# A change to a kernel

A Trainium2 kernel in raw Bass. Each change is traced through the code before it is run; then its result is given, and at the end why.

## The inputs

From the reference program:

~~~python
kernel_name = 'mk_hybrid_d1_jaxref_r8_50ffb7'
~~~

The reference program's inputs, by name, type and shape:

~~~text
L0_attn_a_x: float32 [16, 256, 128]
L0_attn_a_Wq: float32 [128, 128]
L0_attn_a_Wk: float32 [128, 128]
L0_attn_a_Wv: float32 [128, 128]
L0_attn_a_Wo: float32 [128, 128]
L0_attn_a_bo: float32 [128]
L0_attn_a_rel_emb: float32 [32, 16]
L0_attn_b_Wq: float32 [128, 1024]
L0_attn_b_Wkv: float32 [128, 2048]
L0_attn_b_Wout: float32 [1024, 128]
L0_attn_b_bout: float32 [128]
L0_ffn_gate_w: float32 [16, 128]
L0_ffn_Wg: float32 [16, 256, 128]
L0_ffn_Wu: float32 [16, 256, 128]
L0_ffn_Wd: float32 [16, 128, 256]
L0_ffn_Ws_g: float32 [256, 128]
L0_ffn_Ws_u: float32 [256, 128]
L0_ffn_Ws_d: float32 [128, 256]
~~~

## The kernel

This version passes the check below. Parts that the changes do not touch are left out, as marked.

~~~python
import math
from contextlib import ExitStack, contextmanager
import numpy as np
import concourse.bass as bass
from concourse import mybir
F32 = mybir.dt.float32
F32R = mybir.dt.float32r
BF16 = mybir.dt.bfloat16
ALU = mybir.AluOpType
ACT = mybir.ActivationFunctionType
AX = mybir.AxisListType
NB = 16
N = 256
D = 128
# ... lines 15 to 19 left out
def semaphores(nc, tag, names):
    held = {n: nc.alloc_semaphore(tag + n) for n in names.split()}
# ... lines 22 to 24 left out
def need(eng, sem, value):
    if isinstance(value, int) and value <= 0:
        return
    eng.wait_ge(sem, value)
def values(eng, *terms):
    return [t if isinstance(t, int) else eng.snap(t) for t in terms]
def stats_tiles(nc, dve, chain, x, b, stat, mv, gate):
# ... lines 32 to 35 left out
    for half in range(NH):
        last = nc.vector.bn_aggr(mv[:, half, :], stat[:, half, :])
    return last
def rstd_tiles(nc, pool, mv, consts, rstd, added, count):
    two = lambda c: consts[:, c:c + 1].broadcast_to([128, NH])
    nc.gpsimd.tensor_tensor(rstd[:, 0, :], mv[:, :, 1], two(0), ALU.add).then_inc(added, 1)
    pool.wait_ge(added, count)
    return nc.gpsimd.tensor_tensor(rstd[:, 1, :], rstd[:, 0, :], two(1), ALU.pow)
def norm_tiles(nc, x, b, mv, rstd, xn):
    for half in range(NH):
        last = nc.vector.tensor_scalar(xn[:, half, :], x[:, 2 * b + half, :], mv[:, half, 0:1],
                                       rstd[:, 1, half:half + 1], ALU.subtract, ALU.mult)
    return last
class Chain:
# ... lines 50 to 54 left out
    def reach(self, n=None):
        self.eng.wait_ge(self.sem, self.base + (self.n if n is None else n))
    def close(self):
        assert self.n == self.links, (self.n, self.links)
def causal_attention(nc, ctx, x, ident, x_in, wq, wk, wv, wo, bo, rel_emb, buckets):
    H, DH = 16, 8
    GROUPS, GH = 4, 4
    SCALE = DH ** -0.5
    LT, LP, LN_ = 2, 4, 6
# ... lines 64 to 66 left out
    def sb(name, shape, dt=F32):
        return ctx.enter_context(nc.sbuf_tensor("a_" + name, shape, dt))
    def bank(name):
        return ctx.enter_context(nc.psum_tensor("a_" + name, [128, 512], F32))
# ... lines 71 to 77 left out
    stat, mv, rstd = sb("stat", [128, NH, 6]), sb("mv", [128, NH, 2]), sb("rstd", [128, 2, NH])
    gate, gate2, consts = sb("gate", [128, 1]), sb("gate2", [1, 1]), sb("consts", [128, 2])
    xn = sb("xn", [128, NH, D])
# ... lines 81 to 96 left out
    S, PT = [bank("S0"), bank("S1")], [bank("PT0"), bank("PT1")]
    OT, ON, QK, M = bank("OT"), bank("ON"), bank("QK"), bank("M")
    names = ("w_loaded rel_loaded hot_loaded x0_loaded x_loaded bo_loaded w_split dist_done dist_copied dist_stored "
             "bias_loaded v_cleared prep mv veps rstd sc mx ex tr ptv pta ot ots on o of ofs wo x_done xn_r xt xth xtl qk q1 rs q2 q3 kept "
             "packed v vs xb msk norm")
# ... lines 102 to 119 left out
    def _(sp):
        for n, w in enumerate((wq, wk, wv, wo)):
            sp.dma_start(w_in[:, n, :], w).then_inc(s["w_loaded"], 16)
# ... lines 123 to 135 left out
        def pack(b, par):
            for p, ready in ((0, "q1"), (1, "q2"), (2, "q3")):
                sp.wait_ge(s[ready], b + 1)
# ... lines 139 to 147 left out
        def iteration(b, par, attend, prep):
            if prep:
# ... lines 150 to 152 left out
    def _(pool):
# ... lines 154 to 162 left out
        def prep_r(b):
            pool.wait_ge(s["mv"], b + 1)
            rstd_tiles(nc, pool, mv, consts, rstd, s["veps"], b + 1).then_inc(s["rstd"], 1)
        def prep(b):
# ... lines 167 to 169 left out
            nc.gpsimd.tensor_tensor(part[2][:, :], rest[:, :], part[1][:, :], ALU.subtract).then_inc(s["q3"], 1)
            pool.wait_ge(s["bo_loaded"], 16)
            pool.wait_ge(s["xn_r"], b + 1)
            nc.gpsimd.tensor_tensor(x[:, bass.ds(2 * b, 2), :], x[:, bass.ds(2 * b, 2), :],
                                    bo_all[:, :].rearrange("p (a d) -> p a d", a=1).broadcast_to([128, NH, D]),
                                    ALU.add).then_inc(s["xb"], 1)
        prep_r(0)
        prep(0)
        def iteration(b, par, attend, pr):
            if pr:
                prep_r(b + 1)
                prep(b + 1)
        stepper(pool, iteration)
    @blk.tensor
    def _(pe):
# ... lines 185 to 188 left out
        def transpose_x(b):
# ... lines 190 to 193 left out
            for half in range(NH):
                last = nc.tensor.transpose(M[:, 128 * half:128 * half + 128], xn[:, half, :], ident[:, :])
            last.then_inc(s["xt"], 1)
        def project(b):
            pe.wait_ge(s["w_split"], 2)
            pe.wait_ge(s["xtl"], b + 1)
            need(pe, s["rs"], b)
            for side in range(2):
                out = QK[:, N * side:N * side + N]
                nc.tensor.matmul(out, w_hi[:, side, :], xt_hi[:, :], start=True, stop=False)
                nc.tensor.matmul(out, w_hi[:, side, :], xt_lo[:, :], start=False, stop=False)
                last = nc.tensor.matmul(out, w_lo[:, side, :], xt_hi[:, :], start=False, stop=True)
            last.then_inc(s["qk"], 1)
            for half in range(NH):
                out, cols = M[:, D * half:D * half + D], slice(128 * half, 128 * half + 128)
                nc.tensor.matmul(out, xt_hi[:, cols], w_hi[:, 2, :], start=True, stop=False)
                nc.tensor.matmul(out, xt_lo[:, cols], w_hi[:, 2, :], start=False, stop=False)
                last = nc.tensor.matmul(out, xt_hi[:, cols], w_lo[:, 2, :], start=False, stop=True)
            last.then_inc(s["v"], 1)
        def scores(b, par, h):
            if h == 0:
                pe.wait_ge(s["packed"], 16 * NDMA * (b + 1))
            need(pe, s["mx"], H * b + h - 1)
            q, k = qk_pack[0][par][:, h, :], qk_pack[1][par][:, h, :]
            nc.tensor.matmul(S[h % 2][:, 0:128], q[:, 0:128], k[:, 0:128], start=True, stop=True)
            nc.tensor.matmul(S[h % 2][:, 128:384], q[:, 128:256], k[:, :], start=True, stop=True).then_inc(s["sc"], 1)
# ... lines 220 to 235 left out
        def attend_v(b, par, j):
            pe.wait_ge(s["pta"], N_EV_ACT * b + j + 1)
            pe.wait_ge(s["ptv"], (H - N_EV_ACT) * b + 3 * j + 3)
            if j == 0:
                pe.wait_ge(s["vs"], b + 1)
            need(pe, s["ots"], GROUPS * b + j)
            for kt, cols, src in ((0, slice(0, 256), slice(0, 256)), (1, slice(128, 256), slice(256, 384))):
# ... lines 243 to 254 left out
        def turn_back(b, free_of):
            pe.wait_ge(s["o"], GROUPS * (b + 1))
            need(pe, s["vs"], free_of)
# ... lines 258 to 267 left out
        project(0)
        def iteration(b, par, attend, prep):
            for step in range(H if attend else 12):
                if attend:
                    scores(b, par, step)
                n, h = lagged(b, step, LT)
                if real(n) and (attend or step < LT):
# ... lines 275 to 281 left out
                if step == 3 and prep:
                    transpose_x(b + 1)
                if step == 5 and prep:
                    project(b + 1)
                if step == 9 and real(b - 1):
                    turn_back(b - 1, b + 2 if prep else 0)
# ... lines 288 to 291 left out
    def _(act):
        def prep_a(b):
            act.wait_ge(s["xt"], b + 1)
            need(act, s["v"], b)
            nc.scalar.copy(xt_hi[:, :], M[:, 0:N]).then_inc(s["xth"], 1)
        def prep_b(b):
            act.wait_ge(s["qk"], b + 1)
            need(act, s["kept"], 96 * b)
            nc.scalar.copy(part[0][:, :], QK[:, :]).then_inc(s["q1"], 1)
        def prep_c(b, par):
# ... lines 302 to 305 left out
            nc.scalar.copy(v_pad[par][:, :, :, 0:DH],
                           M[:, 0:NH * D].rearrange("p (t h r) -> p t h r", t=NH, r=DH)).then_inc(s["vs"], 1)
        def prep_d(b):
            act.wait_ge(s["rs"], b + 1)
            nc.scalar.copy(part[1][:, :], rest[:, :]).then_inc(s["q2"], 1)
        def exps(b, h):
            act.wait_ge(s["mx"], H * b + h + 1)
            nc.scalar.activation(prob[h % 4][:, 0:128], prob[h % 4][:, 0:128], ACT.Exp, bias=shift[:, h % 4, 0:1], scale=-1.0)
            nc.scalar.activation(prob[h % 4][:, 128:384], prob[h % 4][:, 128:384], ACT.Exp, bias=shift[:, h % 4, 1:2],
                                 scale=-1.0).then_inc(s["ex"], 1)
        def copy_p(b, h):
# ... lines 317 to 321 left out
            nc.scalar.copy(prob_t[h % 8][:, :], PT[h % 2][:, 0:384]).then_inc(s["pta"], 1)
        def copy_o(b, j):
            act.wait_ge(s["ot"], GROUPS * b + j + 1)
            need(act, s["on"], GROUPS * b + j)
            nc.scalar.copy(o_t[:, :], OT[:, 0:N]).then_inc(s["ots"], 1)
# ... lines 327 to 330 left out
        def iteration(b, par, attend, prep):
            for step in range(H if attend else 12):
                if attend:
                    exps(b, step)
                n, h = lagged(b, step, LT)
                if ev_act(h) and real(n) and (attend or step < LT):
# ... lines 337 to 340 left out
                if prep:
# ... lines 342 to 349 left out
                if step == 9 and real(b - 1):
                    act.wait_ge(s["of"], b)
                    nc.scalar.copy(of_t[:, :], M[:, 0:N]).then_inc(s["ofs"], 1)
        stepper(act, iteration)
    @blk.vector
    def _(dve):
        dve.wait_ge(s["w_loaded"], 64)
        nc.vector.tensor_copy(w_hi[:, :, :], w_in[:, 0:3, :]).then_inc(s["w_split"], 1)
        dve.wait_ge(s["w_split"], 1)
        nc.vector.tensor_tensor(w_lo[:, :, :], w_in[:, 0:3, :], w_hi[:, :, :].bitcast(F32), ALU.subtract).then_inc(s["w_split"], 1)
# ... lines 360 to 362 left out
        def prep_a(b):
            chain = Chain(dve, s["prep"], 3, b)
            need(dve, s["xb"], b)
            stats_tiles(nc, dve, chain, x, b, stat, mv, gate).then_inc(s["mv"], 1)
            chain.close()
        def prep_n(b):
            dve.wait_ge(s["rstd"], b + 1)
            need(dve, s["xt"], b)
            norm_tiles(nc, x, b, mv, rstd, xn).then_inc(s["xn_r"], 1)
        def prep_b(b):
            dve.wait_ge(s["xth"], b + 1)
            nc.vector.tensor_tensor(xt_lo[:, :], M[:, 0:N], xt_hi[:, :].bitcast(F32), ALU.subtract).then_inc(s["xtl"], 1)
        def prep_c(b):
            dve.wait_ge(s["q1"], b + 1)
            need(dve, s["q3"], b)
            nc.vector.tensor_tensor(rest[:, :], QK[:, :], part[0][:, :], ALU.subtract).then_inc(s["rs"], 1)
        def copy_and_bias(b, h, cb, ch, attend, copy):
            if attend:
                dve.wait_ge(s["sc"], H * b + h + 1)
                need(dve, s["tr"], H * b + h - 3)
            if copy:
# ... lines 384 to 391 left out
            if attend:
                nc.vector.tensor_tensor_reduce(out=prob[h % 4][:, 0:128], in0=S[h % 2][:, 0:128], in1=bias[:, h, 128:256],
                                               scale=-SCALE, scalar=BIG, op0=ALU.add, op1=ALU.min,
                                               accum_out=shift[:, h % 4, 0:1])
                nc.vector.tensor_tensor_reduce(out=prob[h % 4][:, 128:384], in0=S[h % 2][:, 128:384], in1=bias[:, h, :],
                                               scale=-SCALE, scalar=BIG, op0=ALU.add, op1=ALU.min,
                                               accum_out=shift[:, h % 4, 1:2]).then_inc(s["mx"], 1)
        def normalise(b, j):
            dve.wait_ge(s["on"], GROUPS * b + j + 1)
            turned = ON[:, 0:NH * 128].rearrange("p (t g r) -> p t g r", t=NH, g=GH)
            nc.vector.reciprocal(r_sum[:, :, :], turned[:, :, :, DH]).then_inc(s["norm"], 1)
# ... lines 403 to 405 left out
            nc.vector.tensor_tensor(
                o[:, :, GH * DH * j:GH * DH * (j + 1)].rearrange("p t (g r) -> p t g r", g=GH), turned[:, :, :, 0:DH],
# ... lines 408 to 415 left out
        def iteration(b, par, attend, prep):
            for step in range(H if attend else 12):
                n, h = lagged(b, step, LT)
                copy_and_bias(b, step, n, h, attend, not ev_act(h) and real(n) and (attend or step < LT))
# ... lines 420 to 422 left out
                if prep:
# ... lines 424 to 431 left out
                if step == 11 and real(b - 1):
                    dve.wait_ge(s["wo"], b)
                    dve.wait_ge(s["xb"], b)
                    tiles = bass.ds(2 * (b - 1), 2)
                    nc.vector.tensor_tensor(x[:, tiles, :], x[:, tiles, :], M[:, 0:N].rearrange("p (t d) -> p t d", t=NH),
                                            ALU.add).then_inc(s["x_done"], 1)
# ... lines 438 to 446 left out
def within(b, count):
    return not isinstance(b, int) or 0 <= b < count
def expert_choice_ffn(nc, tag, x, ident, gate_w, wg, wu, wd, ws_g, ws_u, ws_d, slots):
    E, F, CAP = 16, 256, 32
# ... lines 451 to 455 left out
    NG = NB // BG
    with ExitStack() as ctx:
        def sb(name, shape, dt=F32):
            return ctx.enter_context(nc.sbuf_tensor(tag + name, shape, dt))
# ... lines 460 to 469 left out
        with ExitStack() as mid:
            eo_all = mid.enter_context(nc.sbuf_tensor(tag + "eo_all", [128, NB, NJ, D], F32))
            with ExitStack() as sub:
                xg_hi = sub.enter_context(nc.sbuf_tensor(tag + "xg_hi", [128, E, NB, CAP], F32R))
# ... lines 474 to 480 left out
def normalise_and_share(nc, tag, ctx, x, ident, gate_w, ws_g, ws_u, ws_d, slots, logits, xn_all, slot, E, F, FT, CAP):
    sb = lambda name, shape, dt=F32: ctx.enter_context(nc.sbuf_tensor(tag + name, shape, dt))
    bank = lambda name: ctx.enter_context(nc.psum_tensor(tag + name, [128, 512], F32))
    C = 2 * F + E
# ... lines 485 to 487 left out
    stat, mv, rstd = sb("stat", [128, NH, 6]), sb("mv", [128, 2, NH, 2]), sb("rstd", [128, 2, 2, NH])
    xn = [sb(f"xn{u}", [128, NH, D]) for u in range(2)]
# ... lines 490 to 494 left out
    L, Y = bank("L"), bank("Y")
    names = "w_loaded d_loaded split ready mv veps rstd prep xn kept xt xth xtl gu lg lgc gel hid y xadd"
# ... lines 497 to 500 left out
    def _(sp):
        for src, at in ((ws_g, 0), (ws_u, F), (gate_w, 2 * F)):
            sp.dma_start(w_in[:, at:at + src.shape[1]], src).then_inc(s["w_loaded"], 16)
# ... lines 504 to 506 left out
    def _(pool):
        nc.gpsimd.memset(consts[:, 0:1], EPS)
        nc.gpsimd.memset(consts[:, 1:2], -0.5).then_inc(s["ready"], 1)
        pool.wait_ge(s["ready"], 1)
        def iteration(it, par):
            if within(it, NB):
                pool.wait_ge(s["mv"], it + 1)
                need(pool, s["xn"], it - 1)
                rstd_tiles(nc, pool, mv[:, par], consts, rstd[:, par], s["veps"], it + 1).then_inc(s["rstd"], 1)
            b = it - 1
            if within(b, NB):
                pool.wait_ge(s["xn"], b + 1)
                nc.gpsimd.tensor_copy(xn_all[:, bass.ds(2 * b, NH), :], xn[1 - par][:, :, :]).then_inc(s["kept"], 1)
# ... lines 520 to 522 left out
    def _(dve):
        dve.wait_ge(s["w_loaded"], 48)
        dve.wait_ge(s["split"], 1)
        nc.vector.tensor_tensor(w_lo[:, :], w_in[:, :], w_hi[:, :].bitcast(F32), ALU.subtract).then_inc(s["split"], 1)
        def iteration(it, par):
            b = it - 2
            if within(b, NB):
                dve.wait_ge(s["xth"], b + 1)
                need(dve, s["lg"], b - 1)
                nc.vector.tensor_tensor(xt_lo[par][:, :], XT[par][:, 0:N], xt_hi[par][:, :].bitcast(F32),
                                        ALU.subtract).then_inc(s["xtl"], 1)
            b = it - 4
            if within(b, NB):
                dve.wait_ge(s["y"], b + 1)
                nc.vector.tensor_tensor(x[:, bass.ds(2 * b, NH), :], x[:, bass.ds(2 * b, NH), :],
                                        Y[:, 0:N].rearrange("p (t d) -> p t d", t=NH), ALU.add).then_inc(s["xadd"], 1)
            b = it - 3
            if within(b, NB):
# ... lines 541 to 545 left out
            if within(b, NB):
                dve.wait_ge(s["rstd"], b + 1)
                need(dve, s["xt"], b - 1)
                need(dve, s["kept"], b - 1)
                norm_tiles(nc, x, b, mv[:, 1 - par], rstd[:, 1 - par], xn[1 - par]).then_inc(s["xn"], 1)
            if within(it, NB):
                chain = Chain(dve, s["prep"], 3, it)
                stats_tiles(nc, dve, chain, x, it, stat, mv[:, par], gate).then_inc(s["mv"], 1)
# ... lines 554 to 556 left out
    def _(act):
        act.wait_ge(s["w_loaded"], 48)
        nc.scalar.copy(w_hi[:, :], w_in[:, :]).then_inc(s["split"], 1)
        def iteration(it, par):
            b = it - 1
            if within(b, NB):
                act.wait_ge(s["xt"], b + 1)
                need(act, s["lg"], b - 1)
                nc.scalar.copy(xt_hi[1 - par][:, :], XT[1 - par][:, 0:N]).then_inc(s["xth"], 1)
            b = it - 2
            if within(b, NB):
# ... lines 568 to 572 left out
                nc.scalar.copy(logits[:, :, bass.ds(b, 1), :].rearrange("p t a e -> p t (a e)"),
# ... lines 574 to 576 left out
    def _(pe):
        pe.wait_ge(s["d_loaded"], 32)
        pe.wait_ge(s["split"], 2)
        def iteration(it, par):
            b = it - 1
            if within(b, NB):
                pe.wait_ge(s["xn"], b + 1)
                need(pe, s["xtl"], b - 1)
                for half in range(NH):
                    last = nc.tensor.transpose(XT[1 - par][:, 128 * half:128 * half + 128], xn[1 - par][:, half, :],
                                               ident[:, :])
                last.then_inc(s["xt"], 1)
            b = it - 2
            if within(b, NB):
                pe.wait_ge(s["xtl"], b + 1)
                need(pe, s["hid"], b - 1)
                for bank_, at in ((G[par], 0), (U[par], F)):
                    for t in range(FT):
                        out, cols = bank_[:, N * t:N * t + N], slice(at + 128 * t, at + 128 * t + 128)
# ... lines 596 to 600 left out
                for half in range(NH):
                    out, rows, cols = L[:, E * half:E * half + E], slice(128 * half, 128 * half + 128), slice(2 * F, C)
                    nc.tensor.matmul(out, xt_hi[par][:, rows], w_hi[:, cols], start=True, stop=False)
                    nc.tensor.matmul(out, xt_lo[par][:, rows], w_hi[:, cols], start=False, stop=False)
                    last = nc.tensor.matmul(out, xt_hi[par][:, rows], w_lo[:, cols], start=False, stop=True)
                last.then_inc(s["lg"], 1)
            b = it - 3
            if within(b, NB):
# ... lines 609 to 616 left out
def route(nc, tag, ctx, ident, logits, weight, place, E, CAP, BG, NG):
    sb = lambda name, shape, dt=F32: ctx.enter_context(nc.sbuf_tensor(tag + name, shape, dt))
# ... lines 619 to 623 left out
    W = [ctx.enter_context(nc.psum_tensor(tag + f"W{g}", [128, 512], F32)) for g in range(NG)]
    P = [ctx.enter_context(nc.psum_tensor(tag + f"P{g}", [128, 512], F32)) for g in range(NG)]
    s = ctx.enter_context(semaphores(nc, tag, "low exped link weighed turned back"))
# ... lines 627 to 634 left out
    def _(pe):
        pe.wait_ge(s["weighed"], 1)
        for g in range(NG):
            for half in range(NH):
                tiles = weight[:, half, BG * g:BG * (g + 1), :].rearrange("p b e -> p (b e)")
                last = nc.tensor.transpose(W[g][:, 128 * half:128 * half + 128], tiles, ident[:, :])
            last.then_inc(s["turned"], 1)
        for g in range(NG):
# ... lines 643 to 646 left out
            last.then_inc(s["turned"], 1)
    @blk.vector
    def _(dve):
# ... lines 650 to 655 left out
        nc.vector.tensor_tensor(low[:, :, :], flat(logits), over(top[:, :]), ALU.subtract).then_inc(s["low"], 1)
        nc.vector.memset(ones[:, :], 1.0)
        dve.wait_ge(s["exped"], 1)
        link(nc.vector.tensor_reduce(total[:, 0, :], low[:, :, :], AX.X, ALU.add))
        link(nc.vector.reciprocal(total[:, 1, :], total[:, 0, :]))
        nc.vector.tensor_tensor(flat(weight), low[:, :, :], over(total[:, 1, :]), ALU.mult).then_inc(s["weighed"], 1)
        for g in range(NG):
            dve.wait_ge(s["turned"], g + 1)
            last = nc.vector.tensor_copy(left[0][:, g, :], W[g][:, 0:N])
# ... lines 665 to 673 left out
        for g in range(NG):
            last = nc.vector.tensor_tensor_scan(count[:, g, :], ones[:, :], chosen[:, g, :], 0.0, ALU.mult, ALU.add)
# ... lines 676 to 678 left out
        for g in range(NG):
            dve.wait_ge(s["turned"], NG + g + 1)
# ... lines 681 to 687 left out
def gather(nc, tag, ctx, xn_all, place, slot, xg_hi, xg_lo, E, CAP):
    sb = lambda name, shape, dt=F32: ctx.enter_context(nc.sbuf_tensor(tag + name, shape, dt))
    bank = lambda name: ctx.enter_context(nc.psum_tensor(tag + name, [128, 512], F32))
# ... lines 691 to 694 left out
    s = ctx.enter_context(semaphores(nc, tag, "hi lo hot got outh outl"))
# ... lines 696 to 698 left out
    def _(pool):
        def iteration(it, par):
            if within(it, NB):
                pool.wait_ge(s["hi"], it + 1)
                need(pool, s["got"], it - 1)
                nc.gpsimd.tensor_tensor(xs_lo[par][:, :, :], xn_all[:, bass.ds(2 * it, NH), :],
                                        xs_hi[par][:, :, :].bitcast(F32), ALU.subtract).then_inc(s["lo"], 1)
        pipelined(pool, iteration, NB, DEPTH, LEAD)
    @blk.scalar
    def _(act):
        def iteration(it, par):
            if within(it, NB):
                need(act, s["got"], it - 1)
                nc.scalar.copy(xs_hi[par][:, :, :], xn_all[:, bass.ds(2 * it, NH), :]).then_inc(s["hi"], 1)
            b = it - 1
            if within(b, NB):
                act.wait_ge(s["got"], b + 1)
                nc.scalar.copy(xg_hi[:, :, bass.ds(b, 1), :].rearrange("p e a c -> p e (a c)"),
# ... lines 717 to 719 left out
    def _(dve):
        def iteration(it, par):
            if within(it, NB):
# ... lines 723 to 727 left out
            if within(b, NB):
# ... lines 729 to 733 left out
    def _(pe):
        def iteration(it, par):
            if within(it, NB):
# ... lines 737 to 746 left out
def experts(nc, tag, ctx, xg_hi, xg_lo, wg, wu, wd, eo_all, E, F, FT, CAP):
    S = NB * CAP
    ST = S // 128
    UNROLL = 4
    sb = lambda name, shape, dt=F32: ctx.enter_context(nc.sbuf_tensor(tag + name, shape, dt))
    bank = lambda name: ctx.enter_context(nc.psum_tensor(tag + name, [128, 512], F32))
# ... lines 753 to 756 left out
    act_g = sb("act_g", [128, FT, S])
    hid = [sb(f"hid{u}", [128, FT, S]) for u in range(2)]
# ... lines 759 to 806 left out
    def _(act):
        def iteration(e, u, i):
            if within(e, E):
                act.wait_ge(s[f"w_in{u % 2}"], 32 * half_count(e, u, i))
                need(act, s["gu"], FT * (e - 1))
                nc.scalar.copy(w_hi[u % 2][:, :, :], w_in[u % 2][:, :, :]).then_inc(s["w_hi"], 1)
            e, u = e - 1, (u - 1) % UNROLL
            if within(e, E):
# ... lines 815 to 820 left out
    def _(pool):
        def iteration(e, u, i):
            if within(e, E):
                pool.wait_ge(s["w_hi"], e + 1)
                nc.gpsimd.tensor_tensor(w_lo[u % 2][:, :, :], w_in[u % 2][:, :, :], w_hi[u % 2][:, :, :].bitcast(F32),
                                        ALU.subtract).then_inc(s["w_lo"], 1)
# ... lines 827 to 847 left out
    def _(pe):
# ... lines 849 to 857 left out
        def iteration(e, u, i):
            if within(e, E):
                pe.wait_ge(s["w_lo"], e + 1)
                hi = xg_hi[:, bass.ds(e, 1), :, :].rearrange("p a b c -> p (a b c)")
                lo = xg_lo[:, bass.ds(e, 1), :, :].rearrange("p a b c -> p (a b c)")
                for t in range(FT):
                    need(pe, s["hid"], FT * (e - 1) + t + 1)
                    for k, bank_ in enumerate((G[t], U[t])):
                        cols = slice(128 * t, 128 * t + 128)
                        nc.tensor.matmul(bank_[:, :], w_hi[u % 2][:, k, cols], hi, start=True, stop=False)
                        nc.tensor.matmul(bank_[:, :], w_hi[u % 2][:, k, cols], lo, start=False, stop=False)
                        last = nc.tensor.matmul(bank_[:, :], w_lo[u % 2][:, k, cols], hi, start=False, stop=True)
# ... lines 870 to 873 left out
def combine(nc, tag, ctx, x, ident, place, weight, slot, eo_all, E, CAP, NJ):
    sb = lambda name, shape, dt=F32: ctx.enter_context(nc.sbuf_tensor(tag + name, shape, dt))
    bank = lambda name: ctx.enter_context(nc.psum_tensor(tag + name, [128, 512], F32))
# ... lines 877 to 885 left out
    def _(pool):
        def iteration(it, par):
            if within(it, NB):
# ... lines 889 to 894 left out
    def _(dve):
        def iteration(it, par):
            if within(it, NB):
# ... lines 898 to 902 left out
            if within(b, NB):
# ... lines 904 to 907 left out
            if within(b, NB):
                dve.wait_ge(s["y"], b + 1)
                nc.vector.tensor_tensor(x[:, bass.ds(2 * b, NH), :], x[:, bass.ds(2 * b, NH), :],
                                        Y[par][:, 0:N].rearrange("p (t d) -> p t d", t=NH), ALU.add).then_inc(s["xadd"], 1)
        pipelined(dve, iteration, NB, DEPTH, LEAD)
    @blk.scalar
    def _(act):
        def iteration(it, par):
            b = it - 1
            if within(b, NB):
                act.wait_ge(s["t0"], b + 1)
                need(act, s["y"], b - 1)
                nc.scalar.copy(mix_t[1 - par][:, 0:2, :], T[1 - par][0][:, :].rearrange("p (j s) -> p j s", j=2)).then_inc(s["ta"], 1)
        pipelined(act, iteration, NB, DEPTH, LEAD)
    @blk.tensor
    def _(pe):
        def iteration(it, par):
            if within(it, NB):
# ... lines 926 to 932 left out
                                T[par][k][:, at:at + 128],
                                mix[par][:, half, 4 * j:4 * j + 4, :].rearrange("p e c -> p (e c)"), ident[:, :])
                    last.then_inc(s[signal], 1)
            b = it - 1
            if within(b, NB):
                pe.wait_ge(s["ta"], b + 1)
                pe.wait_ge(s["tv"], b + 1)
                need(pe, s["xadd"], b - 1)
                for half in range(NH):
                    for j in range(NJ):
                        rows = eo_all[:, bass.ds(b, 1), j, :].rearrange("p a d -> p (a d)")
                        last = nc.tensor.matmul(Y[1 - par][:, D * half:D * half + D],
                                                mix_t[1 - par][:, j, 128 * half:128 * half + 128], rows,
                                                start=(j == 0), stop=(j == NJ - 1))
                last.then_inc(s["y"], 1)
        pipelined(pe, iteration, NB, DEPTH, LEAD)
def rotary_attention(nc, ctx, x, ident, wqk, wv, wout, bout, cos, sin):
    H, DH = 16, 64
    PAIRS = H // 2
    W = 2 * N
    LT, LS, LP, LO = 2, 4, 4, 5
    def sb(name, shape, dt=F32):
        return ctx.enter_context(nc.sbuf_tensor("b_" + name, shape, dt))
    def bank(name):
        return ctx.enter_context(nc.psum_tensor("b_" + name, [128, 512], F32))
    CW = 3 * H * DH
    VC = 2 * H * DH
    w_in, w_hi, w_lo = sb("w_in", [128, CW]), sb("w_hi", [128, CW], F32R), sb("w_lo", [128, CW], F32R)
    w_out = sb("w_out", [128, PAIRS, D])
    b_all = sb("b_all", [128, D])
    turn_c, turn_s = sb("turn_c", [128, W]), sb("turn_s", [128, W])
    stat, mv, rstd = sb("stat", [128, NH, 6]), sb("mv", [128, NH, 2]), sb("rstd", [128, 2, NH])
    gate, consts, ones = sb("gate", [128, 1]), sb("consts", [128, 2]), sb("ones", [128, 1, 1, 1])
    xn = sb("xn", [128, NH, D])
    xt_hi, xt_lo = sb("xt_hi", [128, N], F32R), sb("xt_lo", [128, N], F32R)
# ... lines 968 to 974 stand in the diff
    shift, total, r_sum = sb("shift", [128, 4, 2]), sb("total", [128, 4, 2]), sb("r_sum", [128, 4, 2])
    r_wide = [sb(f"r_wide{u}", [128, NH, 2, DH]) for u in range(2)]
    r_t = sb("r_t", [128, N])
# ... lines 978 to 984 stand in the diff
    DRAIN = 10
    def stepper(eng, iteration):
        iteration(0, 0, True, True)
        with eng.Fori(0, LOOPS) as i:
            for u in range(2):
                iteration(2 * i + 1 + u, (1 + u) % 2, True, True)
        iteration(NB - 1, (NB - 1) % 2, True, False)
        iteration(NB, NB % 2, False, False)
    def lagged(b, step, lag):
        return (b, step - lag) if step >= lag else (b - 1, step - lag + H)
    def due(b, step, lag, attend):
        n, h = lagged(b, step, lag)
        return (n, h) if (not isinstance(n, int) or n >= 0) and (attend or step < lag) else None
    def projecting(b, step, prep):
        if step in (1, 3):
# ... lines 1000 to 1005 stand in the diff
    Y_STEP = 5
    blk = ctx.enter_context(nc.Block())
    @blk.sync
    def _(sp):
        sp.dma_start(w_in[:, 0:VC], wqk).then_inc(s["w_loaded"], 16)
        sp.dma_start(w_in[:, VC:CW], wv).then_inc(s["w_loaded"], 16)
        sp.dma_start(turn_c[:, :], cos).then_inc(s["c_loaded"], 16)
        sp.dma_start(turn_s[:, :], sin).then_inc(s["c_loaded"], 16)
        sp.dma_start(w_out[:, :, :], wout.rearrange("(t p) d -> p t d", p=128)).then_inc(s["c_loaded"], 16)
        sp.dma_start(b_all[:, :], bout.rearrange("(a d) -> a d", a=1).broadcast_to([128, D])).then_inc(s["c_loaded"], 16)
    @blk.gpsimd
    def _(pool):
        nc.gpsimd.memset(consts[:, 0:1], EPS)
        nc.gpsimd.memset(consts[:, 1:2], -0.5)
        nc.gpsimd.memset(ones[:, :, :, :], 1.0).then_inc(s["ready"], 1)
        pool.wait_ge(s["ready"], 1)
        pool.wait_ge(s["c_loaded"], 64)
        def prep_r(b):
            pool.wait_ge(s["mv"], b + 1)
            rstd_tiles(nc, pool, mv, consts, rstd, s["veps"], b + 1).then_inc(s["rstd"], 1)
        def prep_x(b):
            pool.wait_ge(s["xn"], b + 1)
            nc.gpsimd.tensor_tensor(x[:, bass.ds(2 * b, 2), :], x[:, bass.ds(2 * b, 2), :],
                                    b_all[:, :].rearrange("p (a d) -> p a d", a=1).broadcast_to([128, NH, D]),
                                    ALU.add).then_inc(s["xb"], 1)
        def rotate(b, p):
            pool.wait_ge(s["sw"], PAIRS * b + p + 1)
# ... lines 1033 to 1040 stand in the diff
            two = r_sum[:, h % 4 - 1:h % 4 + 1, :].rearrange("p h (t a) -> p t h a", a=1)
            nc.gpsimd.tensor_tensor(r_wide[(h // 2) % 2][:, :, :, :], two.broadcast_to([128, NH, 2, DH]),
                                    ones[:, :, :, :].broadcast_to([128, NH, 2, DH]), ALU.mult).then_inc(s["rw"], 1)
        prep_r(0)
        prep_x(0)
        for p in range(PAIRS - 2):
# ... lines 1047 to 1056 stand in the diff
                    prep_x(b + 1)
        stepper(pool, iteration)
    @blk.tensor
    def _(pe):
        pe.wait_ge(s["c_loaded"], 64)
        pe.wait_ge(s["split"], 1)
        def transpose_x(b):
            pe.wait_ge(s["xn"], b + 1)
            need(pe, s["sw"], PAIRS * b)
            for half in range(NH):
                last = nc.tensor.transpose(QK[:, 128 * half:128 * half + 128], xn[:, half, :], ident[:, :])
            last.then_inc(s["xt"], 1)
        def project(b, p):
            pe.wait_ge(s["xtl"], b + 1)
            need(pe, s["sw"], PAIRS * b + p)
            for k in range(2):
                out, cols = QK[:, N * k:N * k + N], slice(128 * (2 * p + k), 128 * (2 * p + k) + 128)
                nc.tensor.matmul(out, w_hi[:, cols], xt_hi[:, :], start=True, stop=False)
                nc.tensor.matmul(out, w_hi[:, cols], xt_lo[:, :], start=False, stop=False)
                last = nc.tensor.matmul(out, w_lo[:, cols], xt_hi[:, :], start=False, stop=True)
            last.then_inc(s["qkp"], 1)
        def project_v(b, c):
            pe.wait_ge(s["xtl"], b + 1)
            need(pe, s["vs"], 4 * b + c)
            if c == 0:
                need(pe, s["xadd"], b - 1)
            rows = slice(128 * (c // 2), 128 * (c // 2) + 128)
            cols = slice(VC + 512 * (c % 2), VC + 512 * (c % 2) + 512)
            nc.tensor.matmul(VY[:, :], xt_hi[:, rows], w_hi[:, cols], start=True, stop=False)
# ... lines 1086 to 1098 stand in the diff
            need(pe, s["pt"], H * b + h - 1)
            for t in range(NH):
                for kt in range(NH):
                    last = nc.tensor.transpose(PT[h % 2][:, N * kt + 128 * t:N * kt + 128 * t + 128],
                                               prob[h % 4][:, t, 128 * kt:128 * kt + 128], ident[:, :])
            last.then_inc(s["tr"], 1)
        def attend_v(b, par, p):
            pe.wait_ge(s["pt"], H * b + 2 * p + 2)
            if p == 0:
                pe.wait_ge(s["vs"], 4 * (b + 1))
            need(pe, s["o"], PAIRS * b + p)
            for kt in range(NH):
                for g in range(2):
                    h = 2 * p + g
                    last = nc.tensor.matmul(OT[DH * g:DH * g + DH, 0:N], v[par][:, kt, DH * h:DH * h + DH],
                                            prob_t[h % 4][:, kt, :], start=(kt == 0), stop=(kt == NH - 1))
            last.then_inc(s["ot"], 1)
        def turn_sums(b, p):
            pe.wait_ge(s["rw"], PAIRS * b + p + 1)
            need(pe, s["nts"], PAIRS * b + p)
            for t in range(NH):
                last = nc.tensor.transpose(M[:, 128 * t:128 * t + 128],
                                           r_wide[p % 2][:, t, :, :].rearrange("p h d -> p (h d)"), ident[:, :])
            last.then_inc(s["nt"], 1)
        def project_out(b):
            pe.wait_ge(s["o"], PAIRS * (b + 1))
            pe.wait_ge(s["vs"], 4 * min(b + 2, NB) if isinstance(b, int) else 4 * (b + 2))
            for half in range(NH):
                for p in range(PAIRS):
                    last = nc.tensor.matmul(VY[:, D * half:D * half + D], o_t[:, p, 128 * half:128 * half + 128],
                                            w_out[:, p, :], start=(p == 0), stop=(p == PAIRS - 1))
            last.then_inc(s["y"], 1)
        transpose_x(0)
        for p in range(PAIRS - 2):
            project(0, p)
        for c in range(4):
# ... lines 1135 to 1146 stand in the diff
                    attend_v(nh[0], par if step >= LP else 1 - par, nh[1] // 2)
                if (nh := due(b, step, LS, attend)) is not None and nh[1] % 2:
# ... lines 1149 to 1154 stand in the diff
    @blk.scalar
    def _(act):
        act.wait_ge(s["w_loaded"], 32)
        nc.scalar.copy(w_hi[:, :], w_in[:, :]).then_inc(s["hi"], 1)
        def prep_t(b):
            act.wait_ge(s["xt"], b + 1)
            need(act, s["qkp"], PAIRS * b)
            need(act, s["vp"], 4 * b)
            nc.scalar.copy(xt_hi[:, :], QK[:, 0:N]).then_inc(s["xth"], 1)
        def copy_v(b, par, c):
            act.wait_ge(s["vp"], 4 * b + c + 1)
            need(act, s["ot"], PAIRS * (b - 1))
            nc.scalar.copy(v[par][:, c // 2, 512 * (c % 2):512 * (c % 2) + 512], VY[:, :]).then_inc(s["vs"], 1)
        def exps(b, h):
            act.wait_ge(s["mx"], H * b + h + 1)
            need(act, s["tr"], H * b + h - 3)
            for t in range(NH):
                last = nc.scalar.activation(prob[h % 4][:, t, :], S[h % 2][:, N * t:N * t + N], ACT.Exp,
                                            bias=shift[:, h % 4, t:t + 1], accum_out=total[:, h % 4, t:t + 1])
            last.then_inc(s["ex"], 1)
        def copy_p(b, h):
            act.wait_ge(s["tr"], H * b + h + 1)
            need(act, s["ot"], PAIRS * b + h // 2 - 1)
            nc.scalar.copy(prob_t[h % 4][:, :, :], PT[h % 2][:, :].rearrange("p (k q) -> p k q", k=NH)).then_inc(s["pt"], 1)
        def copy_sums(b, p):
# ... lines 1180 to 1198 stand in the diff
    @blk.vector
    def _(dve):
        dve.wait_ge(s["hi"], 1)
        nc.vector.tensor_tensor(w_lo[:, :], w_in[:, :], w_hi[:, :].bitcast(F32), ALU.subtract).then_inc(s["split"], 1)
        dve.wait_ge(s["c_loaded"], 64)
        def prep_a(b):
            chain = Chain(dve, s["prep"], 3, b)
            need(dve, s["xb"], b)
            stats_tiles(nc, dve, chain, x, b, stat, mv, gate).then_inc(s["mv"], 1)
            chain.close()
        def prep_n(b):
            dve.wait_ge(s["rstd"], b + 1)
            need(dve, s["xt"], b)
            norm_tiles(nc, x, b, mv, rstd, xn).then_inc(s["xn"], 1)
        def prep_b(b):
            dve.wait_ge(s["xth"], b + 1)
            nc.vector.tensor_tensor(xt_lo[:, :], QK[:, 0:N], xt_hi[:, :].bitcast(F32), ALU.subtract).then_inc(s["xtl"], 1)
        def rotate(b, p):
            dve.wait_ge(s["qkp"], PAIRS * b + p + 1)
# ... lines 1218 to 1223 stand in the diff
            nc.vector.tensor_reduce(shift[:, h % 4, :], S[h % 2][:, :].rearrange("p (t k) -> p t k", t=NH), AX.X,
                                    ALU.max, negate=True).then_inc(s["mx"], 1)
        def inverse(b, h):
            dve.wait_ge(s["ex"], H * b + h + 1)
            need(dve, s["rw"], PAIRS * b + h // 2 - 1)
            nc.vector.reciprocal(r_sum[:, h % 4, :], total[:, h % 4, :]).then_inc(s["rc"], 1)
        def normalise(b, p):
            dve.wait_ge(s["ot"], PAIRS * b + p + 1)
            dve.wait_ge(s["nts"], PAIRS * b + p + 1)
            if p == 0:
                need(dve, s["y"], b)
            nc.vector.tensor_tensor(o_t[:, p, :], OT[:, 0:N], r_t[:, :], ALU.mult).then_inc(s["o"], 1)
        prep_a(0)
        prep_n(0)
# ... lines 1238 to 1255 stand in the diff
                    tiles = bass.ds(2 * (b - 1), 2)
                    nc.vector.tensor_tensor(x[:, tiles, :], x[:, tiles, :], VY[:, 0:N].rearrange("p (t d) -> p t d", t=NH),
                                            ALU.add).then_inc(s["xadd"], 1)
                if prep and step == 0:
                    prep_a(b + 1)
                if prep and step == 2:
                    prep_n(b + 1)
        stepper(dve, iteration)
def distance_buckets():
    hot = np.zeros((33, 384), np.float32)
    for u in range(384):
        n = 127 - u + 128
        if n < 0:
            hot[32, u] = 1.0
        elif n < 16:
            hot[n, u] = 1.0
        else:
            hot[min(16 + int(math.log(n / 16) / math.log(8) * 16 + 1e-9), 31), u] = 1.0
    return hot
def load_constants(nc, x, x_in, ident, ident_in, with_x):
    with nc.semaphore("ident_loaded") as loaded, nc.Block() as blk:
        @blk.sync
        def _(sp):
            sp.dma_start(ident[:, :], ident_in).then_inc(loaded, 16)
            if with_x:
                sp.dma_start(x[:, :, :], x_in.rearrange("b (t p) d -> p (b t) d", p=128)).then_inc(loaded, 16)
            sp.wait_ge(loaded, 32 if with_x else 16)
def store(nc, x, out):
    with nc.semaphore("stored") as stored, nc.Block() as blk:
        @blk.sync
        def _(sp):
            sp.dma_start(out.rearrange("b (t p) d -> p (b t) d", p=128), x[:, :, :]).then_inc(stored, 16)
            sp.wait_ge(stored, 16)
def build(nc, t, out, parts=("a", "f1", "b", "f2")):
# ... lines 1290 to 1339 left out
~~~

## The check

Each version is built for the chip and then run in the instruction-level simulator with its race detector on. The run must end, and the outputs must be finite and agree with the reference within bounds. A version can fail by a data race, a semaphore race, a deadlock, NaN or inf, wrong values, a read of memory that it has not written, or a refusal by the build. The simulator fills memory that was never written with NaN and refuses most reads of bytes that still belong to an earlier tile.

## Change 1, to the kernel above

~~~diff
--- before.py
+++ after.py
@@ -968,7 +968,8 @@
     swapped = [sb(f"swapped{u}", [128, W]) for u in range(2)]
     scaled = [sb(f"scaled{u}", [128, W]) for u in range(2)]
     turned = sb("turned", [128, W])
-    qk = sb("qk", [128, PAIRS, W])
+    qk = [sb(f"qk{u}", [128, W]) for u in range(2)]
+    qk_hi, qk_lo = sb("qk_hi", [128, PAIRS, W], F32R), sb("qk_lo", [128, PAIRS, W], F32R)
     v = [sb(f"v{u}", [128, NH, H * DH]) for u in range(2)]
     prob = [sb(f"prob{n}", [128, 2, N]) for n in range(4)]
     prob_t = [sb(f"prob_t{n}", [128, 2, N]) for n in range(4)]
@@ -978,7 +979,7 @@
     o_t = sb("o_t", [128, PAIRS, N])
     S, PT = [bank("S0"), bank("S1")], [bank("PT0"), bank("PT1")]
     OT, M, QK, VY = bank("OT"), bank("M"), bank("QK"), bank("VY")
-    names = ("w_loaded c_loaded hi split ready prep mv veps rstd xn xb xt xth xtl qkp sw tu qk vp vs "
+    names = ("w_loaded c_loaded hi split ready prep mv veps rstd xn xb xt xth xtl qkp sw tu qk qh ql vp vs "
              "sc mx ex tr pt rc rw nt nts ot o y xadd")
     s = ctx.enter_context(semaphores(nc, "b_", names))
     LOOPS = (NB - 2) // 2
@@ -1000,6 +1001,12 @@
             return (b, PAIRS - 2 + step // 2) if within(b, NB) else None
         if step % 2 and prep:
             return b + 1, step // 2 - 2
+        return None
+    def splitting(b, step, prep):
+        if step in (1, 3, 5):
+            return (b, PAIRS - 3 + step // 2) if within(b, NB) else None
+        if step % 2 and prep:
+            return b + 1, step // 2 - 3
         return None
     X_STEP = 4
     V_STEPS = (6, 8, 10, 12)
@@ -1033,8 +1040,8 @@
             need(pool, s["qk"], PAIRS * b + p)
             nc.gpsimd.tensor_tensor(turned[:, :], swapped[p % 2][:, :], turn_s[:, :], ALU.mult).then_inc(s["tu"], 1)
             pool.wait_ge(s["tu"], PAIRS * b + p + 1)
-            need(pool, s["sc"], H * (b - 1) + 2 * p + 2)
-            nc.gpsimd.tensor_tensor(qk[:, p, :], scaled[p % 2][:, :], turned[:, :], ALU.add).then_inc(s["qk"], 1)
+            need(pool, s["ql"], PAIRS * b + p - 1)
+            nc.gpsimd.tensor_tensor(qk[p % 2][:, :], scaled[p % 2][:, :], turned[:, :], ALU.add).then_inc(s["qk"], 1)
         def widen(b, h):
             pool.wait_ge(s["rc"], H * b + h + 1)
             need(pool, s["nt"], PAIRS * b + h // 2 - 1)
@@ -1047,10 +1054,10 @@
             rotate(0, p)
         def iteration(b, par, attend, prep):
             for step in range(H if attend else DRAIN):
+                if (nh := due(b, step, LT, attend)) is not None and nh[1] % 2:
+                    widen(*nh)
                 if (pq := projecting(b, step, prep)) is not None:
                     rotate(*pq)
-                if (nh := due(b, step, LT, attend)) is not None and nh[1] % 2:
-                    widen(*nh)
                 if prep and step == 0:
                     prep_r(b + 1)
                 if prep and step == 2:
@@ -1086,13 +1093,14 @@
             nc.tensor.matmul(VY[:, :], xt_lo[:, rows], w_hi[:, cols], start=False, stop=False)
             nc.tensor.matmul(VY[:, :], xt_hi[:, rows], w_lo[:, cols], start=False, stop=True).then_inc(s["vp"], 1)
         def scores(b, h):
-            pe.wait_ge(s["qk"], PAIRS * b + h // 2 + 1)
+            pe.wait_ge(s["ql"], PAIRS * b + h // 2 + 1)
             need(pe, s["ex"], H * b + h - 1)
             rows = slice(DH * (h % 2), DH * (h % 2) + DH)
-            q, k = qk[rows, h // 2, 0:N], qk[rows, h // 2, N:W]
             for t in range(NH):
-                last = nc.tensor.matmul(S[h % 2][:, N * t:N * t + N], q[:, 128 * t:128 * t + 128], k[:, :],
-                                        start=True, stop=True)
+                out, q, k = S[h % 2][:, N * t:N * t + N], slice(128 * t, 128 * t + 128), slice(N, W)
+                nc.tensor.matmul(out, qk_hi[rows, h // 2, q], qk_hi[rows, h // 2, k], start=True, stop=False)
+                nc.tensor.matmul(out, qk_hi[rows, h // 2, q], qk_lo[rows, h // 2, k], start=False, stop=False)
+                last = nc.tensor.matmul(out, qk_lo[rows, h // 2, q], qk_hi[rows, h // 2, k], start=False, stop=True)
             last.then_inc(s["sc"], 1)
         def transpose_p(b, h):
             pe.wait_ge(s["ex"], H * b + h + 1)
@@ -1135,12 +1143,10 @@
             project_v(0, c)
         def iteration(b, par, attend, prep):
             for step in range(H if attend else DRAIN):
-                if (pq := projecting(b, step, prep)) is not None:
-                    project(*pq)
+                if attend:
+                    scores(b, step)
                 if step == X_STEP and prep:
                     transpose_x(b + 1)
-                if attend:
-                    scores(b, step)
                 if (nh := due(b, step, LT, attend)) is not None:
                     transpose_p(*nh)
                 if (nh := due(b, step, LP, attend)) is not None and nh[1] % 2:
@@ -1149,6 +1155,8 @@
                     turn_sums(nh[0], nh[1] // 2)
                 if step == Y_STEP and not (isinstance(b, int) and b == 0):
                     project_out(b - 1)
+                if (pq := projecting(b, step, prep)) is not None:
+                    project(*pq)
                 if step in V_STEPS and prep:
                     project_v(b + 1, V_STEPS.index(step))
         stepper(pe, iteration)
@@ -1180,19 +1188,27 @@
             act.wait_ge(s["nt"], PAIRS * b + p + 1)
             need(act, s["o"], PAIRS * b + p)
             nc.scalar.copy(r_t[:, :], M[:, 0:N]).then_inc(s["nts"], 1)
+        def split_hi(b, p):
+            act.wait_ge(s["qk"], PAIRS * b + p + 1)
+            need(act, s["sc"], H * (b - 1) + 2 * p + 2)
+            nc.scalar.copy(qk_hi[:, p, :], qk[p % 2][:, :]).then_inc(s["qh"], 1)
         prep_t(0)
+        for p in range(PAIRS - 3):
+            split_hi(0, p)
         for c in range(4):
             copy_v(0, 0, c)
         def iteration(b, par, attend, prep):
             for step in range(H if attend else DRAIN):
+                if attend:
+                    exps(b, step)
                 if step == X_STEP and prep:
                     prep_t(b + 1)
-                if attend:
-                    exps(b, step)
                 if (nh := due(b, step, LT, attend)) is not None:
                     copy_p(*nh)
                 if (nh := due(b, step, LS, attend)) is not None and nh[1] % 2:
                     copy_sums(nh[0], nh[1] // 2)
+                if (pq := splitting(b, step, prep)) is not None:
+                    split_hi(*pq)
                 if step in V_STEPS and prep:
                     copy_v(b + 1, 1 - par, V_STEPS.index(step))
         stepper(act, iteration)
@@ -1218,6 +1234,10 @@
             need(dve, s["qk"], PAIRS * b + p - 1)
             nc.vector.tensor_tensor(scaled[p % 2][:, :], QK[:, :], turn_c[:, :], ALU.mult)
             nc.vector.stream_shuffle(swapped[p % 2][:, :], QK[:, :], [i ^ 1 for i in range(32)]).then_inc(s["sw"], 1)
+        def split_lo(b, p):
+            dve.wait_ge(s["qh"], PAIRS * b + p + 1)
+            nc.vector.tensor_tensor(qk_lo[:, p, :], qk[p % 2][:, :], qk_hi[:, p, :].bitcast(F32),
+                                    ALU.subtract).then_inc(s["ql"], 1)
         def greatest(b, h):
             dve.wait_ge(s["sc"], H * b + h + 1)
             need(dve, s["ex"], H * b + h - 3)
@@ -1238,18 +1258,22 @@
         prep_b(0)
         for p in range(PAIRS - 2):
             rotate(0, p)
+            if p:
+                split_lo(0, p - 1)
         def iteration(b, par, attend, prep):
             for step in range(H if attend else DRAIN):
                 if attend:
                     greatest(b, step)
-                if (pq := projecting(b, step, prep)) is not None:
-                    rotate(*pq)
                 if step == X_STEP and prep:
                     prep_b(b + 1)
                 if (nh := due(b, step, LT, attend)) is not None:
                     inverse(*nh)
                 if (nh := due(b, step, LO, attend)) is not None and nh[1] % 2:
                     normalise(nh[0], nh[1] // 2)
+                if (pq := projecting(b, step, prep)) is not None:
+                    rotate(*pq)
+                if (pq := splitting(b, step, prep)) is not None:
+                    split_lo(*pq)
                 if step == Y_STEP and not (isinstance(b, int) and b == 0):
                     dve.wait_ge(s["y"], b)
                     dve.wait_ge(s["xb"], b)
~~~

### Trace

1. Hunks in order.
 - Tiles: `qk` becomes two [128, 512] F32 tiles. `qk_hi` and `qk_lo`, [128, 8, 512] F32R, are new.
 - Semaphores `qh` and `ql` are added.
 - `splitting` is added beside `projecting`.
 - Pool `rotate`: the wait on `sc` becomes a wait on `ql`, and it writes `qk[p % 2]`. In the Pool step, `widen` moves ahead of `rotate`.
 - PE `scores`: waits `ql` and issues three matmuls per half. `scores` goes first in the step, and `project` goes near the end.
 - ACT: `split_hi` in the prologue and in steps; `exps` goes ahead of `prep_t`.
 - DVE: `split_lo` in the prologue and in steps; `rotate` moves after `normalise`.

2. Space. Per partition:
 - The w tiles take 36,864 bytes, w_out 4,096, b_all 512 and turn_c/s 4,096. xn and the xt pair take 3,072.
 - swapped, scaled and turned take 10,240, the new qk group 4,096 + 32,768 = 36,864, and v 16,384.
 - prob and prob_t take 16,384, r_wide and r_t 3,072, and o_t 8,192.
 - That is 139,776 bytes. With x at 16,384 and ident at 512 it is about 157,000 bytes with small tiles. The Trainium skill's SBUF page gives about 208 KiB usable, so there is ample room. No PSUM bank is added.

3. Index tables. `projecting` gives p=6, 7 of b at steps 1, 3, and p=0..5 of b+1 at steps 5, 7, ..., 15. `splitting` gives 5, 6, 7 of b at steps 1, 3, 5, and 0..4 of b+1 at steps 7..15. The prologue does `range(PAIRS - 3)` on ACT, p=0..4. On DVE `if p: split_lo(0, p - 1)` also gives 0..4. Each pair is split once and in order on both engines. In the last iteration (b=15, prep False), steps 1, 3, 5 split 5, 6, 7. At b=16 `within` is false, so None. Counts end at 128 on qh, ql and qk alike.

4. Is `qk[p % 2]` overwritten too early? Pool waits `ql >= 8b+p-1`.
 - For b=0, p=2 that is 1: pair 0 split.
 - For b=1, p=0 it is 7: pair 6 of b=0, the same slot. For p=1 it is 8: pair 7.
 - `split_lo` waits `qh`, so ACT's read of that slot is also over when ql rises. Both readers are covered.

5. Are `qk_hi` and `qk_lo` overwritten while PE reads them? ACT has `need(act, s["sc"], H * (b - 1) + 2 * p + 2)`. At b=1, p=0 it is 2, so heads 0 and 1 of b=0 are complete. At b=0, p=7 it is -16+16=0 and is skipped. `sc` rises on each head's last matmul, and the TensorE page says matmuls complete in program order, so all six of a head are covered. DVE's write of `qk_lo` follows `qh`, which follows that wait. DVE's older read of `qk_hi` precedes the older `ql`, which `scores` had waited for. Ordered.

6. Does `scores` read only written bytes? It waits `ql >= 8b + h//2 + 1`. At h=0, b=0 that is 1, so `split_lo(0,0)` wrote 512 columns of qk_lo[:,0], and qh made qk_hi[:,0] complete. The latest split of b, pair 7 at step 5, is needed at step 14.

7. Operands of the new matmuls. All are F32R, with rows 0-63 or 64-127, 128 stationary columns and 256 moving columns. Output half t lies within one bank. The group for t=0 ends before t=1 starts, so the second `start` clearing bits in the bank destroys no open sum. Even heads use S0 and odd heads S1, so the two row tiles never share a score bank. The hi copy goes SBUF to SBUF on ACT. The DVE subtract takes the bitcast F32 view, the same form as `xt_lo`. Terms hi·hi + hi·lo + lo·hi leave out only lo·lo, a second-order residue. The Trainium skill does not say anything that forbids float32r on 64 rows at partition 64.

8. Does the prologue deadlock? DVE: rotate 0, rotate 1, split 0, rotate 2, split 1, and so on. Split 0 waits qh 1, from ACT after qk 1, from Pool after sw 1: done. Pool rotate 2 needs ql 1 and sw 3; DVE issues split 0 before rotate 2, and from Pool rotate 2 needs only qk 1. PE `project(0,p)` needs sw p. The last split, 4, needs qk 5, for which Pool needs ql 3. ACT then runs `copy_v`, releasing `project_v`. No cycle.

9. Early steps, b=0.
 - Step 1: DVE greatest(1), rotate(6), split_lo(5). rotate(6) needs qkp 7; PE's project(6) follows scores(1), which is ready. split_lo(5) needs ACT's split_hi(5), which follows exps(1), fed by the greatest already issued.
 - Step 3: Pool widen(0,1) needs rc 2, and DVE issues inverse(1) ahead of rotate(7). The orders agree.
 - ACT copy_p(0,1) precedes split_hi(6) and waits for PE's transpose_p(1) in step 3, before project(7). No wait points back to a later DVE item.

10. Step 4 exchanges. PE's `transpose_x(b+1)` needs sw >= 8(b+1), given by rotate(b,7) at step 3. It overwrites QK only after that. ACT `prep_t` needs qkp 8(b+1), met by project(b,7) at the end of step 3. DVE `prep_b` waits `xth`; ACT's exps(b,4) before it needs greatest(b,4), issued first. Project(b+1,0) at step 5 waits xtl and cannot overwrite QK under `prep_b`.

11. Step 5 now has `project_out(b-1)` before project(b+1,0), and DVE rotate(b+1,0) ahead of the x addition. project_out needs o >= 8b, from normalise(b-1,7) at step 4, so rotate is not waiting on itself. project_v at step 6 still waits xadd b.

12. A middle step, 15. DVE rotate(b+1,5) needs PE's project 5, after turn_sums(b,5). That needs rw from widen(b,11) at Pool step 13, and nts from copy_sums(b,4) at ACT step 13. split_lo(b+1,4) needs split_hi(4), which needs Pool's rotate(4) of step 13, which needs split_lo 2 of step 11. ACT's copy_p(b,13) before it needs ot 8b+5, from attend_v(b,4) at step 13. At step 7 Pool's rotate(b+1,1) needs ql 8(b+1), the split of step 5. All waits point to earlier work.

13. Each new semaphore has one incrementing engine: qh on ACT, ql on DVE. Moving `widen` leaves its rc and nt waits intact.

14. Nothing found breaks ordering, space or arithmetic. The riskiest new access is the reuse of the two `qk` slots across Pool, ACT and DVE, closed by `need(pool, s["ql"], PAIRS * b + p - 1)` together with split_lo's wait on `qh`. The residual doubt is float32r on half the rows. The forecast is that the version will pass.

Verdict before the run: it passes the check (chance of passing: 87 in 100).

### Result

The version passed the check.

## Why change 1 passed

A near version deadlocked:

~~~text
DeadlockException: Deadlock detected!
simulate(): machine quiescent with 8 timeline(s) still parked — deadlock:
  The program has branches, so an instruction said to be still to come may never run.
  Core 0: PL is stuck at I-5082 (TensorTensor, kernel.py:1044): b_ql (Sem120) is 5 and must be >= 6. Everything found on this core that adds to it has run; DVE I-8185 (TensorTensor, kernel.py:1239) is the last in program order.
  Core 0: DVE is stuck at I-8249 (EventSemaphore, just before kernel.py:1235): b_qkp (Sem115) is 9 and must be >= 10. PE I-5690 (Matmult, kernel.py:1083) would add 1, but comes 9 instructions after I-5680, where PE is stuck; 22 more instructions would add to it.
[cut]
~~~

From that version to this one:

~~~diff
--- before.py
+++ after.py
@@ -1273,4 +1273,6 @@
                 if (pq := projecting(b, step, prep)) is not None:
                     rotate(*pq)
+                if (pq := splitting(b, step, prep)) is not None:
+                    split_lo(*pq)
                 if step == Y_STEP and not (isinstance(b, int) and b == 0):
                     dve.wait_ge(s["y"], b)
~~~

The likeliest break was the three-engine handshake over the two `qk` slots. Pool's `need(pool, s["ql"], PAIRS * b + p - 1)` lets pair p overwrite a slot only after pair p-2 is split, so every rotate must be matched by a `split_lo`. In the DVE loop this is kept by `if (pq := splitting(b, step, prep)) is not None:` and `split_lo(*pq)`.

The near version lacks exactly those two lines. Its DVE prologue splits pairs 0 to 4, so `ql` stops at 5. The message shows Pool needing 6: that is 8·0+7-1, `rotate(0, 7)` at step 3. It also says everything that adds to `ql` has run. DVE is parked on `qkp` 9 of 10, which fits `rotate(1, 1)` at step 7. PE is stuck shortly before the matmul that would raise it. The message is cut there; likely PE waits in `turn_sums(0, 1)` for `rw`, since Pool never reaches `widen(0, 3)` at step 5.

With the lines present, `split_lo(0, 5)` runs at DVE step 1, raising `ql` to 6 before Pool's step 3, and later splits keep pace. The rule, that a wait needs enough increments issued without a cycle, comes from the code and the message.

The trace in hindsight. The forecast was right. Steps 3 and 4 decided it together: step 3 counts one split per pair, prologue and loop, to 128, and step 4 ties each slot reuse to `ql`. Steps 8, 9 and 12 then check that the engines' orders form no cycle, including Pool at step 7 needing `ql` 8(b+1) from the split at step 5. The recounts hold: 139,776 bytes in step 2, `ql` thresholds 1, 7 and 8 in step 4, `sc` 2 in step 5.

Step 7's doubt about float32r on 64 rows is settled for the build and simulator only; a chip was not run. Step 2 leans on left-out lines: what else `build` holds in SBUF beside these tiles is not printed.

To carry over. When a buffer is cut to a few slots guarded by a semaphore from a new consumer stage, count that stage's increments in prologue, loop and last iteration against the producer's highest threshold, then check the issue order on each engine for a cycle.
